# A change to a kernel

A Trainium2 kernel in raw Bass. Each change is traced through the code before it is run; then its result is given, and at the end why.

## The inputs

From the reference program:

~~~python
kernel_name = 'mk_xattn_ffn_d1_seqx_r8_5b15f4'
~~~

The reference program's inputs, by name, type and shape:

~~~text
x: float32 [8, 256, 128]
ctx_1024: float32 [8, 256, 128]
L0_xattn_igate_w: float32 [8, 384]
L0_xattn_igate_b: float32 [8]
L0_xattn_fgate_w: float32 [8, 384]
L0_xattn_fgate_b: float32 [8]
L0_xattn_norm_w: float32 [128]
L0_ffn_shared_up: float32 [2, 64, 128]
L0_ffn_shared_down: float32 [2, 128, 64]
L0_ffn_routed_up: float32 [16, 64, 128]
L0_ffn_routed_down: float32 [16, 128, 64]
L0_ffn_router_w: float32 [16, 128]
~~~

## The kernel

This version passes the check below. Parts that the changes do not touch are left out, as marked.

~~~python
from contextlib import ExitStack
import concourse.bass as bass
from concourse import mybir
P = 128
BATCH, SEQ, DIM = 8, 256, 128
HEADS, HD = 8, 16
TILES = SEQ // P
PAIRS = BATCH // 2
PTILES = 2 * TILES
PTOK = 2 * SEQ
NT = BATCH * TILES
UHEADS = HEADS // 2
VW = 32
ROWS = 2 * HEADS
LO = 32
EXPERTS, TOPK, HID = 16, 4, 64
CHUNKS = EXPERTS // 2 + 1
EPS_LN, EPS_HEAD, EPS_NORMALIZER = 1e-5, 1e-5, 1e-6
LOWEST = -3.0e38
F32 = mybir.dt.float32
F32R = mybir.dt.float32r
ALU = mybir.AluOpType
ACT = mybir.ActivationFunctionType
AX = mybir.AxisListType
CONST_PARTS = [("ident", P), ("blockmask", HEADS * VW), ("spread", 2 * P),
               ("selcol", ROWS), ("normw", DIM), ("reset", PTILES * EXPERTS), ("gwq", 2 * 48),
               ("gwk", 2 * 48), ("gwv", 2 * 48), ("gbias", 1), ("router", EXPERTS)]
CONST_AT, CONSTS = {}, 0
# ... lines 29 to 31 left out
MIN_STEP, F_STEP, G_STEP, M_STEP, SUM_STEP, NEGC_STEP, GATE_STEPS = 1, 2, 3, 4, 5, 6, 6
N_NEG, N_MAX, N_EPS, N_INV, N_SCALED, N_SUM, N_CENTRED, N_VAR, NORM_STEPS = 1, 2, 3, 4, 5, 6, 7, 8, 8
(R_SUM, R_TOP, R_INV, R_ABOVE, R_EQUAL, R_NABOVE, R_RANK, R_PLACE, R_TIES, R_CHOSEN,
 R_PROB, ROUTER_STEPS) = 1, 2, 3, 4, 5, 6, 7, 8, 9, 10, 11, 11
def build(nc, x, ctx_rows, ctx_cols, consts, up_w, down_w, out):
    with ExitStack() as stack:
        def sb(name, shape, dt=F32):
            return stack.enter_context(nc.sbuf_tensor(name, shape, dt))
        def sem(name):
            return stack.enter_context(nc.semaphore(name))
# ... lines 42 to 48 left out
        def const(name, rows=P):
            a, n = CONST_AT[name]
            return cst[0:rows, a:a + n]
# ... lines 52 to 75 left out
        FM = sb("FM", [ROWS, SEQ])
# ... lines 77 to 86 left out
        D = sb("D", [P, 2, UHEADS, TILES, P])
        C = sb("C", [P, 2, UHEADS, TILES, P])
# ... lines 89 to 130 left out
        def spare(slot):
            return kflat[:, slot * PTOK:(slot + 1) * PTOK]
# ... lines 133 to 142 left out
        pE = stack.enter_context(nc.psum_tensor("pE", [P, UHEADS, TILES, P], F32))
        pQK = stack.enter_context(nc.psum_tensor("pQK", [P, UHEADS, TILES, P], F32))
        pH = [stack.enter_context(nc.psum_tensor(f"pH{k}", [P, 512], F32)) for k in range(2)]
        pS = stack.enter_context(nc.psum_tensor("pS", [P, 512], F32))
        pT = stack.enter_context(nc.psum_tensor("pT", [P, 512], F32))
        def spread_bank(n):
            return pQK[:, 2 * (n % 2):2 * (n % 2) + 2, :, :].rearrange("p h k s -> p (h k s)")
        def routed(n):
            g, c = divmod(n, CHUNKS)
            return g * (CHUNKS - 1) + min(c + 1, CHUNKS - 1)
# ... lines 153 to 167 left out
        xhat_half = sem("xhat_half")
        D_zeroed = sem("D_zeroed")
        split_G = sem("split_G")
        yT_rest = sem("yT_rest")
        qT_in_psum = sem("qT_in_psum")
        qT_ready = sem("qT_ready")
        kmask_zeroed = [sem(f"kmask_zeroed{k}") for k in range(2)]
        kmask_loaded = [sem(f"kmask_loaded{i}") for i in range(PAIRS)]
        gates_in_psum = sem("gates_in_psum")
        gates_ready = sem("gates_ready")
        softplus_steps = sem("softplus_steps")
        gate_steps = sem("gate_steps")
        split_hi = sem("split_hi")
        split_ready = sem("split_ready")
        row_exps = sem("row_exps")
        rows_in_psum = sem("rows_in_psum")
        rows_read = sem("rows_read")
        vw_ready = sem("vw_ready")
        state_in_psum = sem("state_in_psum")
        state_ready = sem("state_ready")
        E_in_psum = sem("E_in_psum")
        QK_in_psum = sem("QK_in_psum")
        exp_done = sem("exp_done")
        D_ready = sem("D_ready")
        C_ready = sem("C_ready")
        hT_in_psum = sem("hT_in_psum")
        hT_ready = sem("hT_ready")
        h_in_psum = sem("h_in_psum")
        norm_steps = sem("norm_steps")
        rstd_steps = sem("rstd_steps")
        hrstd_ready = sem("hrstd_ready")
        squared = sem("squared")
        late_rstd_steps = sem("late_rstd_steps")
        out_steps = sem("out_steps")
        x1_ready = sem("x1_ready")
        ln2_stats = sem("ln2_stats")
        ln2_moments = sem("ln2_moments")
        ln2_logvar = sem("ln2_logvar")
        ln2_rstd = sem("ln2_rstd")
        ln2_late_var = sem("ln2_late_var")
        ln2_late_rstd = sem("ln2_late_rstd")
        ln2_shift = sem("ln2_shift")
        x2hat_ready = sem("x2hat_ready")
        x2T_in_psum = sem("x2T_in_psum")
        x2T_ready = sem("x2T_ready")
        logits_in_psum = sem("logits_in_psum")
        diff_steps = sem("diff_steps")
        router_steps = sem("router_steps")
        rexp_ready = sem("rexp_ready")
        gate_ready = sem("gate_ready")
        gate_in_psum = sem("gate_in_psum")
        gflat_ready = sem("gflat_ready")
        x2lo_ready = sem("x2lo_ready")
        weights_hi = sem("weights_hi")
        weights_lo = sem("weights_lo")
        gateT_ready = sem("gateT_ready")
        spread_in_psum = sem("spread_in_psum")
        up_in_psum = sem("up_in_psum")
        gelu_ready = sem("gelu_ready")
        gact_ready = sem("gact_ready")
        gact_hi_ready = sem("gact_hi_ready")
        gact_lo_ready = sem("gact_lo_ready")
        down_done = sem("down_done")
        yT_ready = sem("yT_ready")
        y_turned = sem("y_turned")
        res_ready = sem("res_ready")
        stored = [sem(f"stored{g}") for g in range(PAIRS)]
        block = stack.enter_context(nc.Block())
        UNITS = 2 * BATCH
        LAST = BATCH - 1
        NCHUNK = PAIRS * CHUNKS
        SLOTS = UNITS + NCHUNK + 3
        SPLIT_FROM, SPLIT_TO = 2, NCHUNK - 3
        LATE = 2
        LAG = 3
        CLOSING = None
        STATS2, RSTD2, SHIFT2, NORM2 = [8, 12, 16, 18], [9, 13, 16, 19], [9, 13, 17, 20], [10, 14, 17, 21]
        TURN_X2, TAKE_X2, LOGITS, DIFFS = [10, 14, 20, 24], [11, 15, 20, 25], [11, CLOSING, 21, 26], [12, CLOSING, 22, 27]
        REXP, ROUTE_A, ROUTE_B, ROUTE_C = [12, CLOSING, 28, 28], [13, 17, 29, 31], [14, 18, 30, 32], [14, 20, 30, 33]
        TURN_GATE, TAKE_GATE, LOW_GATE = [CLOSING, 23, 32, 35], [CLOSING, 23, 32, 35], [CLOSING, 24, 33, 36]
        TAKE_Y = [UNITS + CHUNKS * (g + 1) + LAG - 1 for g in range(PAIRS)]
        TAKE_Y[0] += 3
        TURN_Y = [37, 39] + [s + 2 for s in TAKE_Y[2:]]
        RESIDUAL = [s + 1 for s in TURN_Y]
        WARM_GATES = 3
        WARM_UP = 3
        HOLD = 8
        PIECES = 3
        PW = CHUNKS * P // PIECES
        down_flat = down_sb[:, :, :].rearrange("p c d -> p (c d)")
        down_hi_flat = down_hi[:, :, :].rearrange("p c d -> p (c d)")
        down_lo_flat = down_lo[:, :, :].rearrange("p c d -> p (c d)")
        def split_piece(k):
            a = slice((k % PIECES) * PW, (k % PIECES + 1) * PW)
            if k < PIECES:
                return up_sb[:, a], up_hi[:, a], up_lo[:, a]
            return down_flat[:, a], down_hi_flat[:, a], down_lo_flat[:, a]
        def down_bank(g):
            return pH[0][:, :] if g % 2 == 0 else pT[:, :]
        gates_psum = pH[1][:, 2 * P:4 * P]
        def up_bank(n):
            if n % 3 == 2:
                return pH[1][:, :]
            k = 2 * (n % 3)
            return pE[:, k:k + 2, :, :].rearrange("p h k s -> p (h k s)")
        def logits_psum(j):
            a = 2 * P if j < 2 else 0
            return (pH[1] if j < 2 else pS)[:, a:a + PTILES * EXPERTS]
        state_psum = pH[0][:, 2 * P:4 * P]
        @block.sync
        def _(sp):
            xr = x.rearrange("(i k p) d -> i p k d", k=PTILES, p=P)
            cr = ctx_rows.rearrange("(i k p) d -> i p k d", k=PTILES, p=P)
            orr = out.rearrange("(i k p) d -> i p k d", k=PTILES, p=P)
            def load_pair(i):
                t = slice(i * PTILES, (i + 1) * PTILES)
                sp.dma_start(x_sb[:, t, :], xr[i]).then_inc(x_loaded[i], 16)
                sp.dma_start(ctxT[:, i * PTOK:(i + 1) * PTOK],
                             ctx_cols[:, i * PTOK:(i + 1) * PTOK]).then_inc(ctxT_loaded[i], 16)
                sp.dma_start(ctx_sb[:, t, :], cr[i]).then_inc(ctx_loaded[i], 16)
            def load_keys(i):
                if i >= 2:
                    sp.wait_ge(QK_in_psum, 4 * (i - 1))
                for h_ in range(HEADS):
                    r = slice(h_ * HD, (h_ + 1) * HD)
                    sp.dma_start(kmask[r, i % 2, h_, :], ctx_cols[r, i * PTOK:(i + 1) * PTOK]
                                 ).then_inc(kmask_loaded[i], 16)
            load_pair(0)
            sp.wait_ge(kmask_zeroed[0], 1)
            sp.wait_ge(kmask_zeroed[1], 1)
            load_keys(0)
            load_pair(1)
            sp.wait_ge(kmask_zeroed[1], 2)
            load_keys(1)
            load_pair(2)
            sp.dma_start(up_sb[:, :], up_w).then_inc(weights_loaded, 16)
            sp.dma_start(down_sb[:, :, :], down_w).then_inc(weights_loaded, 16)
            load_pair(3)
            load_keys(2)
            load_keys(3)
            def store(g, tiles):
                sp.dma_start(orr[g][:, tiles, :], res[g % 2].rearrange("p (k d) -> p k d", k=PTILES)[:, tiles, :]
                             ).then_inc(stored[g], 16)
            for g in range(PAIRS - 1):
                sp.wait_ge(res_ready, g + 1)
                store(g, slice(0, PTILES))
            sp.wait_ge(res_ready, PAIRS)
            store(PAIRS - 1, slice(0, PTILES // 2))
            sp.wait_ge(res_ready, PAIRS + 1)
            store(PAIRS - 1, slice(PTILES // 2, PTILES))
            for g in range(PAIRS):
                sp.wait_ge(stored[g], 16 if g < PAIRS - 1 else 32)
        @block.gpsimd
        def _(pool):
            def values(i):
                t = slice(i * PTILES, (i + 1) * PTILES)
                pool.wait_ge(ctx_loaded[i], 16)
                if i >= 2:
                    pool.wait_ge(hT_in_psum, 4 * (i - 1))
                nc.gpsimd.tensor_copy(vx[:, i % 2, :, :, 0:HD],
                                      ctx_sb[:, t, :].rearrange("p t (h d) -> p t h d", d=HD)).then_inc(vx_ready, 1)
            def causal(u):
                pool.wait_ge(exp_done, u + 1)
                d = D[:, u % 2, :, :, :].rearrange("p h k s -> p (h k) s")
                nc.gpsimd.affine_select(out=d, in_=d, pattern=[[0, UHEADS * TILES], [1, P]],
                                        compare_op=ALU.is_ge, fill=0.0, base=0,
                                        channel_multiplier=-1).then_inc(D_ready, 1)
# ... lines 335 to 350 left out
            def second_rstd_late(j):
                pool.wait_ge(ln2_moments, j + 1)
                pool.wait_ge(x2hat_ready, j)
                nc.gpsimd.tensor_scalar(logvar2[:, :], mv2[:, :, 1], EPS_LN, None, ALU.add).then_inc(ln2_late_var, 1)
                pool.wait_ge(ln2_late_var, j - LATE + 1)
                nc.gpsimd.tensor_tensor(rstd2[:, :], logvar2[:, :], power[:, :], ALU.pow
                                        ).then_inc(ln2_late_rstd, 1)
            def low_x2(j):
                cols = slice(j * PTOK, (j + 1) * PTOK)
                pool.wait_ge(x2T_ready, j + 1)
                nc.gpsimd.tensor_tensor(x2lo[:, cols], x2T[:, :], x2hi[:, cols].bitcast(F32),
                                        ALU.subtract).then_inc(x2lo_ready, 1)
            def low_weights(k):
                whole, high, low = split_piece(k)
                pool.wait_ge(weights_hi, k + 1)
                nc.gpsimd.tensor_tensor(low, whole, high.bitcast(F32), ALU.subtract).then_inc(weights_lo, 1)
            def low_gact(n):
                pool.wait_ge(gact_hi_ready, n - SPLIT_FROM + 1)
                nc.gpsimd.tensor_tensor(gact_lo[n % 3], gact[n % 4], gact_hi[n % 3].bitcast(F32),
                                        ALU.subtract).then_inc(gact_lo_ready, 1)
# ... lines 371 to 381 left out
            for v in range(SLOTS):
# ... lines 383 to 394 left out
                for j in range(PAIRS):
                    if v == RSTD2[j] and j >= LATE:
                        second_rstd_late(j)
                for j in range(PAIRS):
                    if v == TAKE_X2[j]:
                        low_x2(j)
                if 0 <= v - 9 < 2 * PIECES:
# ... lines 402 to 406 left out
        def _(act_e):
            def first_rstd(i):
                act_e.wait_ge(ln1_moments, i + 1)
                nc.scalar.activation(logvar1[:, :], mv1[:, i % 2, :, 1], ACT.Ln, bias=eps_ln[:, :]
                                     ).then_inc(ln1_logvar, 1)
                act_e.wait_ge(ln1_logvar, i + 1)
                if i >= 2:
                    act_e.wait_ge(ln1_shift, i - 1)
                nc.scalar.activation(rstd1[:, i % 2, :], logvar1[:, :], ACT.Exp, scale=-0.5).then_inc(ln1_rstd, 1)
            def first_norm(i):
                act_e.wait_ge(ln1_shift, i + 1)
                if i:
                    act_e.wait_ge(qT_in_psum, i)
                for k in range(PTILES if i else PTILES // 2):
                    last = nc.scalar.activation(xhat[:, k, :], x_sb[:, i * PTILES + k, :], ACT.Identity,
                                                scale=rstd1[:, i % 2, k:k + 1], bias=shift1[:, i % 2, k:k + 1])
                last.then_inc(xhat_ready, 1)
            def take_queries(i):
                act_e.wait_ge(qT_in_psum, i + 1)
                if i >= 2:
                    act_e.wait_ge(QK_in_psum, 4 * (i - 1))
                    act_e.wait_ge(rows_read, i - 1)
                nc.scalar.activation(qT[:, i % 2, :], pS[:, :], ACT.Copy, scale=HD ** -0.5).then_inc(qT_ready, 1)
# ... lines 430 to 442 left out
            def high_rows(i):
                act_e.wait_ge(gate_steps, GATE_STEPS * i + G_STEP)
                if i == 0:
                    act_e.wait_ge(pool_consts, 1)
                if i >= 2:
                    act_e.wait_ge(E_in_psum, 4 * (i - 1))
                nc.scalar.activation(Gst[0:ROWS, i % 2, :], Grow[:, :], ACT.Copy).then_inc(split_hi, 1)
                act_e.wait_ge(gate_steps, GATE_STEPS * i + M_STEP)
                nc.scalar.activation(Mst[0:ROWS, i % 2, :], Mrow[:, :], ACT.Copy, scale=-1.0).then_inc(split_hi, 1)
            def row_factors(i):
                act_e.wait_ge(gate_steps, GATE_STEPS * i + NEGC_STEP)
                if i:
                    act_e.wait_ge(rows_in_psum, i)
                nc.scalar.activation(rowq[0:ROWS, 0:P], Grow[:, 0:P], ACT.Exp, bias=negc[:, :])
                nc.scalar.activation(rowq[32:32 + ROWS, :], FM[:, :], ACT.Exp, scale=-1.0)
                nc.scalar.activation(erow[:, :], Mrow[:, P:SEQ], ACT.Exp, scale=-1.0,
                                     bias=Mrow[:, P - 1:P]).then_inc(row_exps, 1)
            def decay(u):
                act_e.wait_ge(E_in_psum, u + 1)
                if u >= 2:
                    act_e.wait_ge(C_ready, u - 1)
                nc.scalar.activation(D[:, u % 2, :, :, :].rearrange("p h k s -> p (h k s)"),
                                     pE[:, :, :, :].rearrange("p h k s -> p (h k s)"), ACT.Exp).then_inc(exp_done, 1)
            def take_heads(u):
                act_e.wait_ge(hT_in_psum, u + 1)
                if u >= 2:
                    act_e.wait_ge(h_in_psum, u - 1)
                nc.scalar.activation(hT[:, u % 2, :], pH[u % 2][:, 0:TILES * P], ACT.Copy).then_inc(hT_ready, 1)
            def square_heads(b):
                act_e.wait_ge(norm_steps, NORM_STEPS * b + N_CENTRED)
                nc.scalar.activation(hsq[:, :, :], hc[:, b % 2, :, :], ACT.Square).then_inc(squared, 1)
            def head_rstd(b):
                act_e.wait_ge(norm_steps, NORM_STEPS * (b + 1))
                if b >= 2:
                    act_e.wait_ge(x1_ready, b - 1)
                nc.scalar.activation(hln[:, b % 2, :], hvar[:, b % 2, :], ACT.Ln, bias=eps_head[:, :], scale=1.0 / HD
                                     ).then_inc(rstd_steps, 1)
                act_e.wait_ge(rstd_steps, b + 1)
                nc.scalar.activation(hrstd[:, b % 2, :], hln[:, b % 2, :], ACT.Exp, scale=-0.5).then_inc(hrstd_ready, 1)
            def second_rstd(j):
                act_e.wait_ge(ln2_moments, j + 1)
                nc.scalar.activation(logvar2[:, :], mv2[:, :, 1], ACT.Ln, bias=eps_ln[:, :]).then_inc(ln2_logvar, 1)
                act_e.wait_ge(ln2_logvar, j + 1)
                nc.scalar.activation(rstd2[:, :], logvar2[:, :], ACT.Exp, scale=-0.5).then_inc(ln2_rstd, 1)
            def second_norm(j, tiles):
                act_e.wait_ge(ln2_shift, j + 1)
                for k in tiles:
                    last = nc.scalar.activation(x2hat[:, j % 2, k, :], x1[:, j * PTILES + k, :], ACT.Identity,
                                                scale=rstd2[:, k:k + 1], bias=shift2[:, k:k + 1])
                if tiles[-1] == PTILES - 1:
                    last.then_inc(x2hat_ready, 1)
            def take_x2(j):
                act_e.wait_ge(x2T_in_psum, j + 1)
                if j:
                    act_e.wait_ge(x2lo_ready, j)
                    act_e.wait_ge(logits_in_psum, j)
                nc.scalar.activation(x2T[:, :], pS[:, :], ACT.Copy)
                nc.scalar.activation(x2hi[:, j * PTOK:(j + 1) * PTOK], pS[:, :], ACT.Copy).then_inc(x2T_ready, 1)
            def router_exp(j):
                act_e.wait_ge(diff_steps, 2 * j + 2)
                if j >= 2:
                    act_e.wait_ge(gate_ready, j - 1)
                nc.scalar.activation(rexp[:, j % 2, :, :], rdif[:, j % 2, :, :], ACT.Exp).then_inc(rexp_ready, 1)
            def take_gateT(j):
                act_e.wait_ge(gate_in_psum, j + 1)
                act_e.wait_ge(pool_consts, 2)
                nc.scalar.activation(gateT[0:EXPERTS, j * PTOK:(j + 1) * PTOK], pS[0:EXPERTS, :], ACT.Copy
                                     ).then_inc(gflat_ready, 1)
            def high_weights(k):
                whole, high, _ = split_piece(k)
                nc.scalar.activation(high, whole, ACT.Copy).then_inc(weights_hi, 1)
# ... lines 514 to 516 left out
                    if n - 4 < SPLIT_FROM:
                        act_e.wait_ge(down_done, n - 3)
                    else:
                        act_e.wait_ge(gact_lo_ready, n - 4 - SPLIT_FROM + 1)
                    dst = gact[n % 4]
                else:
                    if n >= 4:
                        act_e.wait_ge(gact_ready, routed(n - 4))
                    dst = act[n % 4]
                nc.scalar.activation(dst, up_bank(n), ACT.Gelu).then_inc(gelu_ready, 1)
            def high_gact(n):
                if n % CHUNKS == CHUNKS - 1:
                    act_e.wait_ge(gelu_ready, n + 1)
                else:
                    act_e.wait_ge(gact_ready, routed(n))
                if n - 3 >= SPLIT_FROM:
                    act_e.wait_ge(down_done, n - 2)
                nc.scalar.activation(gact_hi[n % 3], gact[n % 4], ACT.Copy).then_inc(gact_hi_ready, 1)
            def take_y(g):
                act_e.wait_ge(down_done, CHUNKS * (g + 1))
                if g >= 2:
                    act_e.wait_ge(y_turned, g - 1)
                halves = [slice(0, PTOK)] if g < PAIRS - 1 else [slice(0, PTOK // 2), slice(PTOK // 2, PTOK)]
                for cols, done in zip(halves, [yT_ready, yT_rest]):
                    nc.scalar.activation(yT[g % 2][:, cols], down_bank(g)[:, cols], ACT.Copy).then_inc(done, 1)
            act_e.dma_start(cst[:, :], consts).then_inc(consts_loaded, 16)
            nc.scalar.preload_act_table_set("natural_log_exp_and_others")
            act_e.wait_ge(dve_consts, 1)
            first_rstd(0)
            first_norm(0)
            take_queries(0)
            take_gates(0)
            high_rows(0)
            row_factors(0)
            decay(0)
            first_rstd(1)
            for v in range(SLOTS):
                i, r = divmod(v, 4)
                n = v - UNITS
                if v == UNITS:
                    take_heads(v - 1)
                    square_heads(LAST - 1)
                    head_rstd(LAST - 1)
                    router_exp(1)
                    take_gateT(0)
                    square_heads(LAST)
                    head_rstd(LAST)
                    nc.scalar.preload_act_table(ACT.Gelu)
                if v + 1 < UNITS:
                    decay(v + 1)
                for j in range(PAIRS):
                    if j < 2 and v == NORM2[j]:
                        second_norm(j, range(PTILES))
                if r == 1 and i + 1 < PAIRS:
                    take_gates(i + 1)
                if 1 <= v < UNITS:
                    take_heads(v - 1)
                if r == 0 and i + 1 < PAIRS:
                    first_norm(i + 1)
                    take_queries(i + 1)
                if r == 2 and i + 1 < PAIRS:
                    high_rows(i + 1)
                    row_factors(i + 1)
                if v < UNITS and v in TAKE_X2:
                    take_x2(TAKE_X2.index(v))
                if 0 <= n < NCHUNK:
                    gelu(n)
                if v >= UNITS and v in TAKE_X2:
                    take_x2(TAKE_X2.index(v))
                if v in TAKE_GATE:
                    take_gateT(TAKE_GATE.index(v))
                if r == 1 and i + 2 < PAIRS:
                    first_rstd(i + 2)
                if v % 2 == 1 and 3 <= v < UNITS - 1:
                    square_heads((v - 3) // 2)
                for j in range(2, PAIRS):
                    if v == NORM2[j]:
                        second_norm(j, range(PTILES // 2))
                    if v == NORM2[j] + 1:
                        second_norm(j, range(PTILES // 2, PTILES))
                if v % 2 == 0 and 4 <= v < UNITS:
                    head_rstd((v - 4) // 2)
                for j in range(LATE):
                    if v == RSTD2[j]:
                        second_rstd(j)
                if v == REXP[0]:
                    router_exp(0)
                if 0 <= v - 8 < 2 * PIECES:
                    if v == 8:
                        act_e.wait_ge(weights_loaded, 32)
                    high_weights(v - 8)
                if SPLIT_FROM <= n - 1 < SPLIT_TO:
                    high_gact(n - 1)
                if v == REXP[3]:
                    nc.scalar.preload_act_table_set("natural_log_exp_and_others")
                    router_exp(2)
                    router_exp(3)
                    nc.scalar.preload_act_table(ACT.Gelu)
                if v in TAKE_Y:
                    take_y(TAKE_Y.index(v))
        @block.tensor
        def _(pe):
            def turn_queries(i):
                pe.wait_ge(xhat_ready, i + 1)
                if i == 0:
                    pe.wait_ge(xhat_half, 1)
                if i:
                    pe.wait_ge(rows_read, i)
                for k in range(PTILES):
                    last = nc.tensor.transpose(pS[:, k * P:(k + 1) * P], xhat[:, k, :], ident)
                last.then_inc(qT_in_psum, 1)
            def gates(i):
                pe.wait_ge(ctxT_loaded[i], 16)
                if i >= 2:
                    pe.wait_ge(hT_ready, 4 * (i - 1))
                for bb in range(2):
                    a = i * PTOK + bb * SEQ
                    nc.tensor.matmul(gates_psum[0:48, :], gwc[:, bb, :], ctxT[:, a:a + SEQ],
                                     start=(bb == 0), stop=False)
                pe.wait_ge(qT_ready, i + 1)
                for bb in range(2):
                    last = nc.tensor.matmul(gates_psum[0:48, :], gwq4[:, bb, :], qT[:, i % 2, bb * SEQ:(bb + 1) * SEQ],
                                            start=False, stop=(bb == 1))
                last.then_inc(gates_in_psum, 1)
            def turn_rows(i):
                pe.wait_ge(row_exps, i + 1)
                if i == 3:
                    pe.wait_ge(x2T_ready, 1)
                for bb in range(2):
                    nc.tensor.matmul(pS[:, bb * P:(bb + 1) * P], const("spread", ROWS)[:, bb * P:(bb + 1) * P],
                                     erow[:, :], start=True, stop=True)
                for k in range(TILES):
                    last = nc.tensor.transpose(pS[:, 256 + 64 * k:256 + 64 * k + 48],
                                               rowq[0:48, k * P:(k + 1) * P], ident[0:48, 0:48])
                last.then_inc(rows_in_psum, 1)
            def exponents(u):
                b, q = divmod(u, 2)
                i, bb = divmod(b, 2)
                pe.wait_ge(split_G, i + 1)
                if u:
                    pe.wait_ge(exp_done, u)
                for k in range(TILES):
                    for half in range(2):
                        r = bb * HEADS + q * UHEADS + 2 * half
                        nc.tensor.matmul(pE[:, 2 * half:2 * half + 2, k, :], Gst[:, i % 2, k * P:(k + 1) * P],
                                         sel[:, r:r + 2, :], start=(k == 0), stop=False, skip_group_check=True)
                pe.wait_ge(split_ready, i + 1)
                for j in range(UHEADS):
                    last = nc.tensor.matmul(pE[:, j, :, :], sel[:, bb * HEADS + q * UHEADS + j, :],
                                            Mst[:, i % 2, :], start=False, stop=True, skip_group_check=True)
                last.then_inc(E_in_psum, 1)
            def products(u):
                b, q = divmod(u, 2)
                i, bb = divmod(b, 2)
                pe.wait_ge(qT_ready, i + 1)
                pe.wait_ge(kmask_loaded[i], 16 * HEADS)
                if u:
                    pe.wait_ge(C_ready, u)
                for j in range(UHEADS):
                    for k in range(TILES):
                        t = (bb * TILES + k) * P
                        last = nc.tensor.matmul(pQK[:, j, k, :], kmask[:, i % 2, q * UHEADS + j, t:t + P],
                                                qT[:, i % 2, t:t + P], start=True, stop=True, skip_group_check=True)
                last.then_inc(QK_in_psum, 1)
            def make_state(b):
                pe.wait_ge(vw_ready, b + 1)
                if b:
                    pe.wait_ge(hT_ready, 2 * b - 1)
                nc.tensor.matmul(state_psum, ctx_sb[:, 2 * b, :],
                                 vw[:, b % 2, :, :].rearrange("p h v -> p (h v)"), start=True, stop=True
                                 ).then_inc(state_in_psum, 1)
            def heads(u):
                b, q = divmod(u, 2)
                i, bb = divmod(b, 2)
                bank = pH[u % 2]
                pe.wait_ge(C_ready, u + 1)
                pe.wait_ge(state_ready, b + 1)
                if u >= 2:
                    pe.wait_ge(hT_ready, u - 1)
                if u % 4 == 1 and u < 4 * (PAIRS - 1):
                    pe.wait_ge(gates_ready, u // 4 + 2)
                if u == LOGITS[0]:
                    pe.wait_ge(diff_steps, 2)
                t = bb * TILES
                for j in range(UHEADS):
                    nc.tensor.matmul(bank[32 * j:32 * j + 32, 0:P], vx[:, i % 2, t, q * UHEADS + j, :],
                                     C[:, u % 2, j, 0, :], start=True, stop=True, skip_group_check=True)
                nc.tensor.matmul(bank[:, P:2 * P], state[:, b % 2, q * P:(q + 1) * P], qdec[:, i % 2, bb, :],
                                 start=True, stop=False, skip_group_check=True)
                for j in range(UHEADS):
                    last = nc.tensor.matmul(bank[32 * j:32 * j + 32, P:2 * P], vx[:, i % 2, t + 1, q * UHEADS + j, :],
                                            C[:, u % 2, j, 1, :], start=False, stop=True, skip_group_check=True)
                last.then_inc(hT_in_psum, 1)
            def turn_heads(u):
                b, q = divmod(u, 2)
                pe.wait_ge(hT_ready, u + 1)
                if q == 0 and b:
                    pe.wait_ge(norm_steps, NORM_STEPS * (b - 1) + N_SCALED)
                for k in range(TILES):
                    a = k * 256 + q * P
                    last = nc.tensor.transpose(pT[:, a:a + P], hT[:, u % 2, k * P:(k + 1) * P], ident)
                last.then_inc(h_in_psum, 1)
            def turn_x2(j):
                pe.wait_ge(x2hat_ready, j + 1)
                if j == 0:
                    pe.wait_ge(qT_ready, PAIRS)
                elif j == 1:
                    pe.wait_ge(rows_read, PAIRS)
                else:
                    pe.wait_ge(gateT_ready, j - 1)
                for k in range(PTILES):
                    last = nc.tensor.transpose(pS[:, k * P:(k + 1) * P], x2hat[:, j % 2, k, :], ident)
                last.then_inc(x2T_in_psum, 1)
            def logits(j):
                pe.wait_ge(x2T_ready, j + 1)
                if j < 2:
                    pe.wait_ge(hT_ready, LOGITS[0] - 1 if j == 0 else UNITS)
                if j == 1:
                    pe.wait_ge(diff_steps, 2)
                for k in range(PTILES):
                    last = nc.tensor.matmul(logits_psum(j)[:, k * EXPERTS:(k + 1) * EXPERTS], x2T[:, k * P:(k + 1) * P],
                                            const("router"), start=True, stop=True)
                last.then_inc(logits_in_psum, 1)
            def turn_gate(j):
                pe.wait_ge(gate_ready, j + 1)
                if j == 0:
                    pe.wait_ge(x2T_ready, 2)
                elif j < PAIRS - 1:
                    pe.wait_ge(diff_steps, 2 * (j + 2))
                else:
                    pe.wait_ge(gateT_ready, j)
                for k in range(PTILES):
                    last = nc.tensor.transpose(pS[0:EXPERTS, k * P:(k + 1) * P], gate[:, k, :], ident)
                last.then_inc(gate_in_psum, 1)
            def spread_gate(n):
                g, c = divmod(n, CHUNKS)
                pe.wait_ge(gateT_ready, g + 1)
                if n < 2:
                    pe.wait_ge(C_ready, UNITS)
                else:
                    pe.wait_ge(gact_ready, routed(n - 2))
                nc.tensor.matmul(spread_bank(n), esel[:, 2 * c:2 * c + 2, :].rearrange("p e n -> p (e n)"),
                                 gateT[:, g * PTOK:(g + 1) * PTOK], start=True, stop=True).then_inc(spread_in_psum, 1)
            def up(n):
                g, c = divmod(n, CHUNKS)
                w, t = slice(c * P, (c + 1) * P), slice(g * PTOK, (g + 1) * PTOK)
                pe.wait_ge(x2lo_ready, g + 1)
                if n >= 3:
                    pe.wait_ge(gelu_ready, n - 2)
                elif n == 2:
                    pe.wait_ge(hT_ready, UNITS)
                    pe.wait_ge(diff_steps, 4)
                else:
                    pe.wait_ge(exp_done, UNITS)
                    pe.wait_ge(weights_lo, PIECES)
                nc.tensor.matmul(up_bank(n), up_hi[:, w], x2hi[:, t], start=True, stop=False)
                nc.tensor.matmul(up_bank(n), up_hi[:, w], x2lo[:, t], start=False, stop=False)
                nc.tensor.matmul(up_bank(n), up_lo[:, w], x2hi[:, t], start=False, stop=True).then_inc(up_in_psum, 1)
            def down(n):
                g, c = divmod(n, CHUNKS)
                first, final = c == 0, c == CHUNKS - 1
                bank = down_bank(g)
                split = SPLIT_FROM <= n < SPLIT_TO
                if not split:
                    if final:
                        pe.wait_ge(gelu_ready, n + 1)
                    else:
                        pe.wait_ge(gact_ready, routed(n))
                else:
                    pe.wait_ge(gact_hi_ready, n - SPLIT_FROM + 1)
                    pe.wait_ge(gact_lo_ready, n - SPLIT_FROM + 1)
                    pe.wait_ge(weights_lo, 2 * PIECES)
                if first:
                    pe.wait_ge(hT_ready, UNITS)
                    pe.wait_ge(norm_steps, NORM_STEPS * LAST + N_SCALED)
                    if g >= 2:
                        pe.wait_ge(yT_ready, g - 1)
                if not split:
                    last = nc.tensor.matmul(bank, down_sb[:, c, :], gact[n % 4], start=first, stop=final)
                else:
                    nc.tensor.matmul(bank, down_hi[:, c, :], gact_hi[n % 3], start=first, stop=False)
                    nc.tensor.matmul(bank, down_lo[:, c, :], gact_hi[n % 3], start=False, stop=False)
                    last = nc.tensor.matmul(bank, down_hi[:, c, :], gact_lo[n % 3], start=False, stop=final)
                last.then_inc(down_done, 1)
            def turn_y(g):
                pe.wait_ge(yT_ready, g + 1)
                if g:
                    pe.wait_ge(res_ready, g)
                else:
                    pe.wait_ge(gateT_ready, PAIRS)
                for k in range(PTILES if g < PAIRS - 1 else PTILES // 2):
                    last = nc.tensor.transpose(pS[:, k * P:(k + 1) * P], yT[g % 2][:, k * P:(k + 1) * P], ident)
                last.then_inc(y_turned, 1)
            def turn_last_half():
                pe.wait_ge(yT_rest, 1)
                for k in range(PTILES // 2, PTILES):
                    last = nc.tensor.transpose(up_bank(0)[:, k * P:(k + 1) * P],
                                               yT[(PAIRS - 1) % 2][:, k * P:(k + 1) * P], ident)
                last.then_inc(y_turned, 1)
            pe.wait_ge(D_zeroed, 1)
            zeros = D[:, 0, 0:2, :, :].rearrange("p h k s -> p (h k s)")
            for _ in range(WARM_UP):
                nc.tensor.matmul(up_bank(0), zeros[:, 0:P], zeros, start=True, stop=True)
            pe.wait_ge(consts_loaded, 16)
            turn_queries(0)
            pe.wait_ge(dve_consts, 2)
            gates(0)
            products(0)
            for _ in range(WARM_GATES):
                nc.tensor.matmul(up_bank(0), zeros[:, 0:P], zeros, start=True, stop=True)
            exponents(0)
            turn_rows(0)
            for v in range(SLOTS):
                i, r = divmod(v, 4)
                if v + 1 < UNITS:
                    exponents(v + 1)
                if v % 2 == 0 and v < UNITS:
                    make_state(v // 2)
                if v % 2 == 1 and 3 <= v < UNITS:
                    turn_heads(v - 3)
                    turn_heads(v - 2)
                if r == 1 and i + 1 < PAIRS:
                    gates(i + 1)
                if v == UNITS:
                    up(0)
                if 1 <= v <= UNITS:
                    heads(v - 1)
                if v + 1 < UNITS:
                    products(v + 1)
                if r == 0 and i + 1 < PAIRS:
                    turn_queries(i + 1)
                if r == 3 and i + 1 < PAIRS:
                    turn_rows(i + 1)
                for j in range(PAIRS):
                    if v == TURN_GATE[j]:
                        turn_gate(j)
                    if v == TURN_X2[j]:
                        turn_x2(j)
                    if v == LOGITS[j]:
                        logits(j)
                n = v - UNITS
                if n == 0:
                    turn_heads(UNITS - 2)
                    turn_heads(UNITS - 1)
                    logits(1)
                    up(1)
                    turn_gate(0)
                    up(2)
                    spread_gate(0)
                    for _ in range(HOLD):
                        nc.tensor.matmul(pS[:, :], up_hi[:, 0:P], x2hi[:, 0:PTOK], start=True, stop=True)
                elif 0 < n < NCHUNK:
                    if n + 2 < NCHUNK:
                        up(n + 2)
                    if n % CHUNKS < CHUNKS - 1:
                        spread_gate(n)
                if n >= LAG:
                    down(n - LAG)
                if v in TURN_Y:
                    turn_y(TURN_Y.index(v))
            turn_y(PAIRS - 1)
            turn_last_half()
        @block.vector
        def _(dve):
            def first_stats(i):
                dve.wait_ge(x_loaded[i], 16)
                for k in range(PTILES):
                    last = nc.vector.bn_stats(st1[:, k, :], x_sb[:, i * PTILES + k, :])
                last.then_inc(ln1_stats, 1)
                dve.wait_ge(ln1_stats, i + 1)
                if i >= 2:
                    dve.wait_ge(ln1_rstd, i - 1)
                for k in range(PTILES):
                    last = nc.vector.bn_aggr(mv1[:, i % 2, k, :], st1[:, k, :])
                last.then_inc(ln1_moments, 1)
            def first_shift(i):
                dve.wait_ge(ln1_rstd, i + 1)
                if i >= 2:
                    dve.wait_ge(xhat_ready, i - 1)
                nc.vector.scalar_tensor_tensor(out=shift1[:, i % 2, :], in0=mv1[:, i % 2, :, 0], scalar=-1.0,
                                               in1=rstd1[:, i % 2, :], op0=ALU.mult,
                                               op1=ALU.mult).then_inc(ln1_shift, 1)
            def gate_rows(i):
                base = GATE_STEPS * i
                dve.wait_ge(gates_ready, i + 1)
                nc.vector.tensor_scalar(zmin[:, :], z[:, :], 0.0, None, ALU.min).then_inc(gate_steps, 1)
                dve.wait_ge(gate_steps, base + MIN_STEP)
                dve.wait_ge(softplus_steps, 3 * i + 3)
                nc.vector.tensor_tensor_scan(Frow[:, :], zmin[:, :], soft[:, :], 0.0, ALU.add,
                                             ALU.subtract).then_inc(gate_steps, 1)
                dve.wait_ge(gate_steps, base + F_STEP)
                if i:
                    dve.wait_ge(row_exps, i)
                nc.vector.tensor_tensor(Grow[:, :], ig[:, :], Frow[:, :], ALU.subtract).then_inc(gate_steps, 1)
                dve.wait_ge(gate_steps, base + G_STEP)
                nc.vector.tensor_tensor_scan(Mrow[:, :], Grow[:, :], Grow[:, :], LOWEST, ALU.max,
                                             ALU.max).then_inc(gate_steps, 1)
                dve.wait_ge(split_hi, 2 * i + 1)
                nc.vector.tensor_tensor(Gst[LO:LO + ROWS, i % 2, :], Grow[:, :],
                                        Gst[0:ROWS, i % 2, :].bitcast(F32), ALU.subtract).then_inc(split_G, 1)
                dve.wait_ge(gate_steps, base + M_STEP)
                dve.wait_ge(split_hi, 2 * i + 2)
                nc.vector.scalar_tensor_tensor(out=Mst[LO:LO + ROWS, i % 2, :], in0=Mrow[:, :], scalar=-1.0,
                                               in1=Mst[0:ROWS, i % 2, :].bitcast(F32), op0=ALU.mult,
                                               op1=ALU.subtract).then_inc(split_ready, 1)
                nc.vector.tensor_tensor(FM[:, :], Frow[:, :], Mrow[:, :], ALU.add).then_inc(gate_steps, 1)
                nc.vector.tensor_scalar(negc[:, :], Mrow[:, P - 1:P], -1.0, None, ALU.mult).then_inc(gate_steps, 1)
            def read_rows(i):
                dve.wait_ge(rows_in_psum, i + 1)
                if i >= 2:
                    dve.wait_ge(hT_in_psum, 4 * (i - 1))
                nc.vector.tensor_tensor(qdec[:, i % 2, :, :], pS[:, 0:2 * P].rearrange("p (b s) -> p b s", b=2),
                                        qT[:, i % 2, :].rearrange("p (b s) -> p b s", b=2)[:, :, P:SEQ], ALU.mult)
                nc.vector.tensor_copy(tokq[:, i % 2, :, :],
                                      pS[:, 256:384].rearrange("p (k c) -> p k c", k=TILES)[:, :, 0:48]
                                      ).then_inc(rows_read, 1)
            def weigh_values(b):
                i, bb = divmod(b, 2)
                dve.wait_ge(rows_read, i + 1)
                dve.wait_ge(vx_zeroed, 1)
                dve.wait_ge(vx_ready, i + 1)
                if b >= 2:
                    dve.wait_ge(state_in_psum, b - 1)
                w = tokq[:, i % 2, 0, bb * HEADS:(bb + 1) * HEADS].unsqueeze(2).to_broadcast([P, HEADS, VW])
                nc.vector.tensor_tensor(vw[:, b % 2, :, :], vx[:, i % 2, bb * TILES, :, :], w, ALU.mult
                                        ).then_inc(vw_ready, 1)
            def weigh(u):
                dve.wait_ge(QK_in_psum, u + 1)
                dve.wait_ge(D_ready, u + 1)
                if u >= 2:
                    dve.wait_ge(hT_in_psum, u - 1)
                flat = "p h k s -> p (h k s)"
                nc.vector.tensor_tensor(C[:, u % 2, :, :, :].rearrange(flat), pQK[:, :, :, :].rearrange(flat),
                                        D[:, u % 2, :, :, :].rearrange(flat), ALU.mult).then_inc(C_ready, 1)
            def mask_state(b):
                dve.wait_ge(state_in_psum, b + 1)
                if b >= 2:
                    dve.wait_ge(hT_in_psum, 2 * b - 2)
                nc.vector.tensor_tensor(state[:, b % 2, :], state_psum, const("blockmask"),
                                        ALU.mult).then_inc(state_ready, 1)
# ... lines 957 to 988 left out
            def head_variance(b):
                dve.wait_ge(squared, b + 1)
                nc.vector.tensor_reduce(hvar[:, b % 2, :], hsq[:, :, :], AX.X, ALU.add).then_inc(norm_steps, 1)
            def second_stats(j):
                dve.wait_ge(x1_ready, 2 * j + 2)
                for k in range(PTILES):
                    last = nc.vector.bn_stats(st2[:, k, :], x1[:, j * PTILES + k, :])
                last.then_inc(ln2_stats, 1)
                dve.wait_ge(ln2_stats, j + 1)
                for k in range(PTILES):
                    last = nc.vector.bn_aggr(mv2[:, k, :], st2[:, k, :])
                last.then_inc(ln2_moments, 1)
            def second_shift(j):
                if j < LATE:
                    dve.wait_ge(ln2_rstd, j + 1)
                else:
                    dve.wait_ge(ln2_late_rstd, j - LATE + 1)
                if j:
                    dve.wait_ge(x2hat_ready, j)
                nc.vector.scalar_tensor_tensor(out=shift2[:, :], in0=mv2[:, :, 0], scalar=-1.0, in1=rstd2[:, :],
                                               op0=ALU.mult, op1=ALU.mult).then_inc(ln2_shift, 1)
            def router_differences(j):
                logit = logits_psum(j).rearrange("p (k e) -> p k e", k=PTILES)
                dve.wait_ge(logits_in_psum, j + 1)
                nc.vector.tensor_reduce(rmax[:, :], logit, AX.X, ALU.max).then_inc(diff_steps, 1)
                dve.wait_ge(diff_steps, 2 * j + 1)
                if j >= 2:
                    dve.wait_ge(rexp_ready, j - 1)
                nc.vector.tensor_tensor(rdif[:, j % 2, :, :], logit, rmax[:, :].unsqueeze(2).to_broadcast([P, PTILES, EXPERTS]),
                                        ALU.subtract).then_inc(diff_steps, 1)
            wide = [P, PTILES, EXPERTS]
            flat_e = "p k e -> p (k e)"
            def route_a(j):
                base = ROUTER_STEPS * j
                rx = rexp[:, j % 2, :, :]
                dve.wait_ge(rexp_ready, j + 1)
                nc.vector.tensor_reduce(rsum[:, :], rx, AX.X, ALU.add).then_inc(router_steps, 1)
                for k in range(PTILES):
                    last = nc.vector.max(top8[:, k, :], rx[:, k, :])
                last.then_inc(router_steps, 1)
                dve.wait_ge(router_steps, base + R_SUM)
                nc.vector.reciprocal(rrec[:, :], rsum[:, :]).then_inc(router_steps, 1)
# ... lines 1031 to 1062 left out
            def low_gate(j):
                cols = slice(j * PTOK, (j + 1) * PTOK)
                dve.wait_ge(gflat_ready, j + 1)
                nc.vector.tensor_tensor(gateT[LO:LO + EXPERTS, cols], pS[0:EXPERTS, :],
                                        gateT[0:EXPERTS, cols].bitcast(F32), ALU.subtract).then_inc(gateT_ready, 1)
            def weigh_experts(n):
                dve.wait_ge(gelu_ready, n + 1)
                dve.wait_ge(spread_in_psum, routed(n))
                if 4 <= n < SPLIT_FROM + 4:
                    dve.wait_ge(down_done, n - 3)
                elif n >= 4:
                    dve.wait_ge(gact_lo_ready, n - 4 - SPLIT_FROM + 1)
                nc.vector.tensor_tensor(gact[n % 4], spread_bank(n), act[n % 4], ALU.mult).then_inc(gact_ready, 1)
            def residual_part(g, bank, tiles):
                view = "p (k d) -> p k d"
                nc.vector.tensor_tensor(res[g % 2].rearrange(view, k=PTILES)[:, tiles, :],
                                        bank[:, :].rearrange(view, k=PTILES)[:, tiles, :],
                                        x1[:, g * PTILES + tiles.start:g * PTILES + tiles.stop, :], ALU.add
                                        ).then_inc(res_ready, 1)
            def add_residual(g):
                dve.wait_ge(y_turned, g + 1)
                if g >= 2:
                    dve.wait_ge(stored[g - 2], 16)
                residual_part(g, pS, slice(0, PTILES if g < PAIRS - 1 else PTILES // 2))
# ... lines 1087 to 1108 left out
            for v in range(SLOTS):
                i, r = divmod(v, 4)
                n = v - UNITS
                if v == DIFFS[0]:
                    router_differences(0)
                for j in range(PAIRS):
                    if v == LOW_GATE[j]:
                        low_gate(j)
                if v == UNITS:
# ... lines 1118 to 1129 left out
                for j in range(LATE, PAIRS):
                    if v == SHIFT2[j]:
                        second_shift(j)
                for j in range(PAIRS):
                    if v == DIFFS[j] and j:
                        router_differences(j)
                if r == 2 and i + 1 < PAIRS:
# ... lines 1137 to 1144 left out
                for j in range(LATE):
                    if v == SHIFT2[j]:
                        second_shift(j)
                if r == 3 and i + 1 < PAIRS:
# ... lines 1149 to 1153 left out
                for j in range(PAIRS):
                    if v == STATS2[j]:
                        second_stats(j)
                    if v == ROUTE_A[j]:
                        route_a(j)
                    if v == ROUTE_B[j]:
                        route_b(j)
                    if v == ROUTE_C[j]:
                        route_c(j)
                if v in RESIDUAL:
# ... lines 1164 to 1169 left out
def kernel(x, ctx_1024, L0_xattn_igate_w, L0_xattn_igate_b, L0_xattn_fgate_w, L0_xattn_fgate_b,
# ... lines 1171 to 1180 left out
    def gate_window(part):
        w = np.zeros((DIM, 2, 48), f32)
        for bb in range(2):
            w[:, bb, bb * HEADS:(bb + 1) * HEADS] = fgw[:, part * DIM:(part + 1) * DIM].T
            w[:, bb, 32 + bb * HEADS:32 + (bb + 1) * HEADS] = igw[:, part * DIM:(part + 1) * DIM].T
        return w.reshape(DIM, 96)
# ... lines 1187 to 1215 left out
    args = [nc.dram_tensor(n, a.shape, mybir.dt.from_np(a.dtype), kind="ExternalInput").ap() for n, a in arrays.items()]
    out = nc.dram_tensor("out", (tokens, DIM), F32, kind="ExternalOutput").ap()
# ... lines 1218 to 1221 left out
~~~

## The check

Each version is built for the chip and then run in the instruction-level simulator with its race detector on. The run must end, and the outputs must be finite and agree with the reference within bounds. A version can fail by a data race, a semaphore race, a deadlock, NaN or inf, wrong values, a read of memory that it has not written, or a refusal by the build. The simulator fills memory that was never written with NaN and refuses most reads of bytes that still belong to an earlier tile.

## Change 1, to the kernel above

~~~diff
--- before.py
+++ after.py
@@ -241,17 +241,16 @@
         LATE = 2
         LAG = 3
         CLOSING = None
-        STATS2, RSTD2, SHIFT2, NORM2 = [8, 12, 16, 18], [9, 13, 16, 19], [9, 13, 17, 20], [10, 14, 17, 21]
-        TURN_X2, TAKE_X2, LOGITS, DIFFS = [10, 14, 20, 24], [11, 15, 20, 25], [11, CLOSING, 21, 26], [12, CLOSING, 22, 27]
-        REXP, ROUTE_A, ROUTE_B, ROUTE_C = [12, CLOSING, 28, 28], [13, 17, 29, 31], [14, 18, 30, 32], [14, 20, 30, 33]
-        TURN_GATE, TAKE_GATE, LOW_GATE = [CLOSING, 23, 32, 35], [CLOSING, 23, 32, 35], [CLOSING, 24, 33, 36]
+        STATS2, RSTD2, SHIFT2, NORM2 = [8, 12, 16, 18], [8, 14, 16, 20], [9, 14, 17, 20], [10, 14, 18, 21]
+        TURN_X2, TAKE_X2, LOGITS, DIFFS = (
+            [10, 15, 20, 24], [11, 16, 20, 25], [11, CLOSING, 21, 26], [12, CLOSING, 22, 27])
+        REXP, ROUTE_A, ROUTE_B, ROUTE_C = [11, CLOSING, 28, 28], [13, 17, 29, 31], [14, 19, 30, 32], [14, 20, 30, 34]
+        TURN_GATE, TAKE_GATE, LOW_GATE = [CLOSING, 23, 31, 36], [CLOSING, 23, 31, 36], [CLOSING, 24, 32, 37]
         TAKE_Y = [UNITS + CHUNKS * (g + 1) + LAG - 1 for g in range(PAIRS)]
-        TAKE_Y[0] += 3
+        TAKE_Y[0] += 2
         TURN_Y = [37, 39] + [s + 2 for s in TAKE_Y[2:]]
         RESIDUAL = [s + 1 for s in TURN_Y]
-        WARM_GATES = 3
-        WARM_UP = 3
-        HOLD = 8
+        WARM_UP, WARM_GATES, HOLD = 3, 2, 8
         PIECES = 3
         PW = CHUNKS * P // PIECES
         down_flat = down_sb[:, :, :].rearrange("p c d -> p (c d)")
~~~

### Trace

1. The diff, in order.
 - `RSTD2` becomes `[8, 14, 16, 20]`: it places `second_rstd` (ScalarE, j < 2) and `second_rstd_late` (GpSimd). Buffers `logvar2`, `rstd2`, `mv2`; semaphores `ln2_logvar`, `ln2_rstd`, `ln2_late_var`, `ln2_late_rstd`.
 - `SHIFT2` becomes `[9, 14, 17, 20]`: VectorE, `shift2`, `ln2_shift`.
 - `NORM2` becomes `[10, 14, 18, 21]`: ScalarE, `x2hat`, `x2hat_ready`.
 - `TURN_X2[1]` 14 to 15 and `TAKE_X2[1]` 15 to 16: bank `pS`, `x2T`, `x2hi`, `x2lo`.
 - `REXP[0]` 12 to 11, `ROUTE_B[1]` 18 to 19, `ROUTE_C[3]` 33 to 34.
 - `TURN_GATE` and `TAKE_GATE` become 31 and 36 for j = 2, 3; `LOW_GATE` becomes 32 and 37: `pS`, `gateT`.
 - `TAKE_Y[0]` loses one slot: `yT[0]`, `pH[0]`.
 - `WARM_GATES` 3 to 2: warm-up matmuls into `up_bank(0)`, which is `pE`. `WARM_UP` and `HOLD` keep their values.

2. `RSTD2[0] = 8`. ScalarE in slot 8 issues `decay(9)`, `take_heads(7)`, `first_norm(3)`, `take_queries(3)`, `head_rstd(2)`, then `second_rstd(0)`, which waits `ln2_moments >= 1`. VectorE raises that in `second_stats(0)` at `STATS2[0] = 8`. Does VectorE need a later ScalarE instruction to get there? `second_stats(0)` needs `x1_ready >= 2`, that is batches 0 and 1; `head_rstd(1)` was issued in ScalarE slot 6. `D_ready` for unit 8 rests on `decay(8)`, slot 7. The slots of `finish` and of the centring are left out, so the whole VectorE slot cannot be listed. Nothing printed points past ScalarE slot 8. `SHIFT2[0] = 9` and `NORM2[0] = 10` follow in the right order.

3. j = 1 of the same tables: all three of `RSTD2[1]`, `SHIFT2[1]`, `NORM2[1]` are now 14. The first two helpers sit on different engines, but rstd and norm share ScalarE. In which order does the ScalarE loop body emit them? Near its top, right after `decay(v + 1)`: `if j < 2 and v == NORM2[j]: second_norm(j, range(PTILES))`. Much later, after the `head_rstd` line: `for j in range(LATE): if v == RSTD2[j]: second_rstd(j)`. For v = 14 the stream is `decay(15)`, `second_norm(1)`, `take_heads(13)`, `head_rstd(5)`, `second_rstd(1)`. `r` is 2 and `i` is 3, so `high_rows` is skipped.

4. Semaphore values for that order. `second_norm(1)` opens with `act_e.wait_ge(ln2_shift, j + 1)`, which is `ln2_shift >= 2`. `ln2_shift` is incremented only in `second_shift`, once per call; `second_shift(0)` in VectorE slot 9 brings it to 1. The second increment comes from `second_shift(1)`, VectorE slot 14. It begins, since 1 < `LATE`, with `dve.wait_ge(ln2_rstd, j + 1)`, which is `ln2_rstd >= 2`. `ln2_rstd` is incremented only by the Exp in `second_rstd`: once in slot 8, and the second time in `second_rstd(1)`.

5. Could another route supply either count? The GpSimd path raises `ln2_late_rstd`, a different semaphore. The later calls `second_shift(2)` and `second_shift(3)` stand behind `second_shift(1)` on VectorE, in slots 17 and 20, so they cannot raise `ln2_shift` first. The partly hidden functions named as such are centre_heads, finish, gelu, normalizers, the routing helpers and take_gates; the two helpers that own these semaphores are printed in full. No printed call of `second_rstd` stands outside its slot table, and the special block at `v == UNITS` calls none.

6. Could the ScalarE queue pass the blocked wait? The Trainium skill, on the TensorE page, says that ACT and DVE are strict FIFO and that only the PE reorders, by pulling weight loads ahead. The wait is also in ScalarE's own instruction stream before `second_rstd(1)`. So the cycle is closed: ScalarE at `ln2_shift >= 2` waits for VectorE, VectorE at `ln2_rstd >= 2` waits for a ScalarE instruction behind that wait. The old `RSTD2[1] = 13` put that instruction a full slot earlier, which is why the same placement of norm worked.

7. `REXP[0] = 11`, which precedes this point. ScalarE ends slot 11 with a wait on `diff_steps >= 2`, raised by `router_differences(0)` at the very start of VectorE slot 12. It needs `logits_in_psum >= 1`. TensorE slot 11 issues `products(12)`, `turn_rows(3)` and `logits(0)`; these need `C_ready >= 12`, `row_exps >= 4` (slot 10), `x2T_ready >= 1` and `hT_ready >= 10`. `take_x2(0)` and `take_heads(10)` are ahead of `router_exp(0)` in ScalarE slot 11. `heads(11)`, which shares `pH[1]`, waits `diff_steps >= 2` in TensorE slot 12. No printed dependence runs backwards here.

8. `TURN_X2[1] = 15`, `TAKE_X2[1] = 16`. The transpose into `pS` waits `x2hat_ready >= 2` and `rows_read >= 4`; `take_x2(1)` at v = 16 is emitted by the `v >= UNITS` branch after `gelu(0)`. `gelu(0)` needs `up(0)`, whose tokens are pair 0 with `x2lo_ready >= 1`, so it does not need pair 1. `logits(1)` in TensorE slot 16 follows `up(0)` and waits `x2T_ready >= 2`. That chain is consistent, though it lies beyond the stop in slot 14.

9. j = 2, 3 of the normalization. `second_rstd_late(3)` at GpSimd slot 20, `second_shift(3)` at VectorE slot 20, norm at 21: three engines, and norm is a slot later on ScalarE. `second_norm(2)` at 18 and 19 precedes `TAKE_X2[2] = 20`. No same-engine inversion.

10. Gate tables. `turn_gate(2)` at 31 waits `gate_ready >= 3` from `route_c(2)` in slot 30, and `diff_steps >= 8` from `DIFFS[3] = 27`. `turn_gate(3)` at 36 waits `gateT_ready >= 3`, raised by `low_gate(2)` at 32; `route_c(3)` is at 34. `TURN_Y[0] = 37` waits `gateT_ready >= 4`, raised by `low_gate(3)` at 37. `TAKE_Y[0]` is 16 + 9 + 2 + 2 = 29, after `down(8)` in slot 27. `pS` stays ordered by these waits.

11. One fewer warm-up matmul alters no count: those matmuls carry no increment, and `exponents(0)` follows on the same engine and restarts the bank with `start=(k == 0)`.

12. Weighing. The cycle of steps 3 to 6 holds on every schedule, since both helpers on ScalarE are emitted in a fixed order, and it is reached in slot 14, before any of the later tables matter. No printed race or uncovered read precedes it. The forecast is a deadlock between `second_norm(1)` on ScalarE and `second_shift(1)` on VectorE.

Verdict before the run: it deadlocks (chance of passing: 2 in 100).

### Result

The version deadlocked.

~~~text
DeadlockException: Deadlock detected!
simulate(): machine quiescent with 13 timeline(s) still parked — deadlock:
  Core 0: DVE waits for ACT, ACT waits for DVE.
  Core 0: DVE is stuck at I-2574 (EventSemaphore, just before kernel.py:1007): ln2_rstd (Sem166) is 1 and must be >= 2. ACT I-605 (Activation, kernel.py:485) would add 1, but comes 10 instructions after I-590, where ACT is stuck.
  Core 0: ACT is stuck at I-590 (Activation, kernel.py:489): ln2_shift (Sem169) is 1 and must be >= 2. DVE I-2575 (TensorScalarPtr, kernel.py:1007) would add 1, but comes 1 instruction after I-2574, where DVE is stuck; 2 more instructions would add to it.
  Core 0: SP is stuck at I-104 (DMACopy, kernel.py:308): res_ready (Sem193) is 0 and must be >= 1. DVE I-2838 (TensorTensor, kernel.py:1077) would add 1, but comes 153 instructions after I-2574, where DVE is stuck; 4 more instru
~~~

## Trying a fix

Steps 3 to 6 found it: I-590 is `second_norm(1)`, needing `ln2_shift` 2; I-605 is `second_rstd(1)`, behind it; I-2574 needs `ln2_rstd` 2. `TAKE_X2[1] = 16` repeats the slip: the `v == UNITS` block's `router_exp(1)` precedes `take_x2(1)`, yet needs it through `logits(1)` and `router_differences(1)`.

~~~diff
--- before.py
+++ after.py
@@ -242,7 +242,7 @@
         LAG = 3
         CLOSING = None
-        STATS2, RSTD2, SHIFT2, NORM2 = [8, 12, 16, 18], [8, 14, 16, 20], [9, 14, 17, 20], [10, 14, 18, 21]
+        STATS2, RSTD2, SHIFT2, NORM2 = [8, 12, 16, 18], [8, 13, 16, 20], [9, 14, 17, 20], [10, 14, 18, 21]
         TURN_X2, TAKE_X2, LOGITS, DIFFS = (
-            [10, 15, 20, 24], [11, 16, 20, 25], [11, CLOSING, 21, 26], [12, CLOSING, 22, 27])
+            [10, 15, 20, 24], [11, 15, 20, 25], [11, CLOSING, 21, 26], [12, CLOSING, 22, 27])
         REXP, ROUTE_A, ROUTE_B, ROUTE_C = [11, CLOSING, 28, 28], [13, 17, 29, 31], [14, 19, 30, 32], [14, 20, 30, 34]
         TURN_GATE, TAKE_GATE, LOW_GATE = [CLOSING, 23, 31, 36], [CLOSING, 23, 31, 36], [CLOSING, 24, 32, 37]
~~~

`RSTD2[1] = 13` raises `ln2_rstd` to 2 before `second_norm(1)`; VectorE already reached the slot 14 shift while ScalarE was parked there, so nothing earlier needs more. `TAKE_X2[1] = 15` follows `take_heads(14)`, and `turn_x2(1)` directly follows `heads(14)`. Semaphore increments per helper stay the same. The residual risk is the late tables, especially GpSimd's slot 20 `second_rstd_late(3)`, whose neighbours are partly left out. Chance of passing: 88 in 100.

The patched version passed the check.

The run confirms that no deadlock, race or wrong value remains in the simulator; the patched version was not run on a chip. The patch cures the fault. It gives up two placements of the change, `RSTD2[1]` at 14 and `TAKE_X2[1]` at 16, and keeps the rest. Both edits ran together, so the second cycle, traced in the code alone, was never met by a run, and neither edit is proven alone.

## Why change 1 failed

A queue does not pass its own wait: an increment placed behind the wait that leads to it never comes. The rule rests on the order of the printed loop body and on the Trainium skill's TensorE page, which gives ACT strict FIFO. What protected `NORM2[1] = 14` before the change was `RSTD2[1] = 13`, and the entry 15 in `TAKE_X2` kept its helper ahead of the closing block. A chip would hang too, since the semaphore cycle is in the program (not run).

The trace in hindsight. The forecast was right, by the real cause; steps 3 to 6 decided it, and step 4 gives the counts that the run reported.
Step 8 is false in "That chain is consistent". It starts from `gelu(0)` and leaves out the block at `v == UNITS`, where ScalarE issues `router_exp(1)` first with its wait `diff_steps >= 4`. No run reached this second deadlock; the patched version has `TAKE_X2[1] = 15` and lacks it.
Step 7 is false in "ends slot 11 with a wait": `high_weights(3)` follows `router_exp(0)`.
Step 2 left the VectorE slot open because of left-out lines; both counts standing at 1 show that the j = 0 round got through its rstd and shift.

To carry over. When a slot table of a software pipeline moves, list each engine's loop body in emission order for the new slot, special closing blocks included, and check that no wait stands ahead of the instruction on the same engine that its count depends on.
